# A change to a kernel

A Trainium2 kernel in raw Bass. Each change is traced through the code before it is run; then its result is given, and at the end why.

## The inputs

From the reference program:

~~~python
kernel_name = 'mk_adaln_ffn_d2_seqx_r4_87d449'
~~~

The reference program's inputs, by name, type and shape:

~~~text
x: float32 [64, 64, 1024]
cond_128: float32 [64, 128]
fside_S_0: float32 [64]
L0_cond_weight: float32 [64, 16, 9]
L0_cond_c_weight: float32 [64, 128]
L0_ffn_weight: float32 [1024, 1024]
L1_cond_W0: float32 [128, 128]
L1_cond_b0: float32 [128]
L1_cond_W1: float32 [128, 128]
L1_cond_b1: float32 [128]
L1_cond_W2: float32 [128, 8]
L1_cond_b2: float32 [8]
L1_cond_weight: float32 [8, 64, 64, 1]
L1_cond_bias_k: float32 [8, 64]
L1_ffn_W: float32 [1024, 1024]
L1_ffn_b: float32 [1024]
L1_ffn_A: float32 [1024, 32]
L1_ffn_Bmat: float32 [32, 1024]
L1_ffn_LiMEs: float32 [8, 32]
~~~

## The kernel

This version passes the check below. Parts that the changes do not touch are left out, as marked.

~~~python
from contextlib import ExitStack
import numpy as np
import concourse.bass as bass
from concourse import mybir
F32 = mybir.dt.float32
F16 = mybir.dt.float16
BF16 = mybir.dt.bfloat16
U32 = mybir.dt.uint32
I32 = mybir.dt.int32
ALU = mybir.AluOpType
ACT = mybir.ActivationFunctionType
AX = mybir.AxisListType
P = 128
# ... lines 14 to 19 left out
NT = B // 2
# ... lines 21 to 35 left out
RING = 6
ORD = 4
KEPT = NT - ORD
SAVED = NT - RING
ORDER = tuple(range(KEPT, NT)) + tuple(range(SAVED, KEPT)) + tuple(range(SAVED))
# ... lines 41 to 43 left out
W_ABS, W_BOUND, W_SUMS, W_SPLIT, W_TURN = 3, 12, 13, 14, 27
# ... lines 45 to 56 left out
def program(nc, x, x_phases, conv_taps, pack, w_nat, w_rows, w_q, mix_w, mix_rows, w_b, b_ffn, out):
    ctx = ExitStack()
    with ctx:
        ctx.enter_context(nc.allow_non_contiguous_dma(reason="small weights"))
        def sb(name, shape, dt):
            return ctx.enter_context(nc.sbuf_tensor(name, shape, dt))
        sems = {}
        def sem(name):
            if name not in sems:
                sems[name] = ctx.enter_context(nc.semaphore(name))
            return sems[name]
        def wait(eng, name, val):
            if val > 0:
                eng.wait_ge(sem(name), val)
# ... lines 71 to 84 left out
        x_in = sb("x_in", [P, 3, L], F32)
        x_ph = sb("x_ph", [P, 3, PHW], F32)
        x_split = sb("x_split", [P, 2, 2, PHW], F16)
        split_flat = x_split[:, :, :, :].rearrange("p s a n -> p (s a n)").bitcast(F32)
        x_part = split_flat[:, 0:2 * L].rearrange("p (a n) -> p a n", a=2)
        yb = sb("yb", [P, 2, 8, MB], F32)
        yv = sb("yv", [P, 8, MB], F32)
        yq_both = sb("yq_both", [P, 2, L], BF16)
        yq = yv[:, :, :].bitcast(F16).rearrange("p s (m w) -> p s m w", w=2)[:, :, :, 0]
        yqT = yq_both[:, :, :].rearrange("p a (s m) -> p a s m", s=PH)
        f_all = sb("f_all", [P, 2 * L + 8], F16)
        f_both = f_all[:, 0:2 * L].rearrange("p (a l) -> p a l", a=2)
        f16 = f_both[:, 0, :]
        abs_junk = f_all[:, L:2 * L].bitcast(BF16)
        phase_junk = f_all[:, L:2 * L + 8].bitcast(BF16)
        x1 = sb("x1", [P, 2, L], F32)
        wst = sb("wst", [P, 2, L], F32)
        wsc_b = sb("wsc_b", [P, L], F32)
        bias_b = sb("bias_b", [P, E], F32)
        x_more = sb("x_more", [P, 2, L], F32)
        row_bias = sb("row_bias", [P, L], F32)
        b_rank = row_bias[0:R, :]
        att_sets = x_more[:, 0, 0:8 * NT].rearrange("p (t s) -> p t s", s=8)
        ident = sb("ident", [P, P], F32)
# ... lines 109 to 114 stand in the diff
        pk = sb("pk", [P, PACK_W], F32)
        b_flat = sb("b_flat", [P, 256], F32)
        kw_flat = sb("kw_flat", [P, 256], F32)
        bias_flat = sb("bias_flat", [P, NL], F32)
        ybias = sb("ybias", [P, NT, GRP, 2], F32)
        agg_b = sb("agg_b", [B, CH], F32)
        mixb_row = sb("mixb_row", [NT, P], F32)
        row_ends = sb("row_ends", [NT, 3, P], F16)
        w_ends = sb("w_ends", [NL, 2, P], F16)
        b_ends = sb("b_ends", [P, 2, NL], F16)
        h0 = sb("h0", [HID, B], F32)
        h1 = sb("h1", [HID, B], F32)
        att = sb("att", [B, NK], F32)
        att_e = sb("att_e", [B, NK], F32)
        att_s = sb("att_s", [B, 4], F32)
        att_n = sb("att_n", [B, NK], F32)
        att_rep = sb("att_rep", [B, 8, NK, 2], F32)
        attT = sb("attT", [NK, B], F32)
        pair_of = sb("pair_of", [B, NT], F32)
        half_of = sb("half_of", [B, 2], F32)
        set_mask = sb("set_mask", [P, 8], F32)
        set_mask_s = sb("set_mask_s", [P, 8], F32)
        wq_max = sb("wq_max", [P, NL], F32)
        wq_scale = sb("wq_scale", [P, NL], F32)
# ... lines 139 to 147 left out
        s_exp = sb("s_exp", [P, 7], F32)
        s_up = sb("s_up", [P, 7], F32)
        s_down = sb("s_down", [P, 7], F32)
        w_sum = sb("w_sum", [P, NL], F32)
        w_max = sb("w_max", [P, 1], F32)
        w_top = sb("w_top", [1, 1], F32)
        w_exp = sb("w_exp", [P, 1], F32)
        w_up = sb("w_up", [P, 1], F32)
        w_down = sb("w_down", [P, 1], F32)
        rowmax = sb("rowmax", [P, 8], F32)
        chanmax = sb("chanmax", [8, CG], F32)
        chanmax_rep = sb("chanmax_rep", [P, PH, CG], F32)
        yscale = sb("yscale", [P, 8], F32)
        yinv = sb("yinv", [P, 8], F32)
        tok_junk = sb("tok_junk", [P, 8], F32)
        tok_scale = sb("tok_scale", [P, NT], F32)
        x_sum = sb("x_sum", [P, NT], F32)
        x_bound = sb("x_bound", [P, 2], F32)
        x_up = sb("x_up", [P, NT], F32)
        x_down = sb("x_down", [P, NT], F32)
        t_sum = sb("t_sum", [P, NT], F32)
        bound = sb("bound", [P, 2, NT], F32)
        t_up = sb("t_up", [P, NT], F32)
# ... lines 171 to 176 stand in the diff
        z_max = sb("z_max", [R, NT], F32)
        z_top = sb("z_top", [NT, 1], F32)
        z_col4 = sb("z_col4", [NT, 4], F32)
        z_both = sb("z_both", [P, 2, NT], F32)
        unscale_d, z_up = z_both[:, 0, :], z_both[:, 1, :]
        z_unit = sb("z_unit", [P, 2], F32)
        row_floor = sb("row_floor", [P, 2], F32)
        pair_down = sb("pair_down", [P, KEPT], F32)
        pair_top = sb("pair_top", [P, PAIRS], F32)
        pair_inv = sb("pair_inv", [P, KEPT], F32)
        gsm = sb("gsm", [P, 6, NJ], F32)
        gmx = sb("gmx", [P, 8], F32)
        g_top = sb("g_top", [2, 1], F32)
        gate = yb[:, 0, :, :].rearrange("p n (j e) -> p n j e", e=E)
        top8 = yv[:, 0, :].rearrange("p (j e) -> p j e", e=E)
        gateT = wsc_b[:, 0:P]
        ps = ctx.enter_context(nc.psum_tensor("ps", [P, 8 * 512], F32))
        def bank(n, k=1):
            return ps[:, n * 512:(n + k) * 512]
        ps_conv, ps_mix, ps_tr, ps_small, ps_dense = bank(0, 2), bank(2, 2), bank(4), bank(5), bank(6, 2)
        ps_trh = ps_tr.bitcast(F16)
        ps_g = bank(2, 4)
        ends_dram = nc.dram_tensor("ends_scratch", [3, NT, P], F16, kind="Internal").ap()
# ... lines 200 to 202 left out
        x2_dram = nc.dram_tensor("x2_scratch", [SAVED, P, L], F32, kind="Internal").ap()
# ... lines 204 to 261 left out
        def _(sp):
# ... lines 263 to 299 left out
            sp.dma_start(bias_b[:, :], b_ffn[0:E].rearrange("(a l) -> a l", a=1).to_broadcast([P, E])).then_inc(sem("b_loaded"), 16)
# ... lines 301 to 303 left out
            sp.dma_start(zT[64:ZW, :], aggb_dram.rearrange("(a n) -> a n", a=1).to_broadcast([ZR, NTOK])).then_inc(sem("agg_b_loaded"), 16)
# ... lines 305 to 308 left out
            def save_x2(t):
                wait(sp, "hi_ready", 2 * t + 2)
                sp.dma_start(x2_dram[t], ring[:, t % RING, :]).then_inc(sem(f"x2_moved{t % RING}"), 16)
# ... lines 312 to 342 left out
                    sp.wait_ge(sem("x1_ready"), 2 * NT)
                elif n < 6:
                    sp.wait_ge(sem("mix_ready"), 2 * NT)
                    sp.wait_ge(sem("x1sum_ready"), SPLIT)
                    sp.wait_ge(sem(f"x1_saved{n % 2}"), 16 * (NT // 2))
                elif n < NXB:
                    sp.wait_ge(sem("t_lo_ready"), 6)
                else:
                    sp.wait_ge(sem(f"xb_moved{n % NXB}"), 32 * (n // NXB))
                sp.wait_ge(sem(f"x1_saved{t % 2}"), 16 * (t // 2 + 1))
                sp.dma_start(xb(n), x1_dram[t]).then_inc(sem(f"xb_moved{n % NXB}"), 16)
            def fetch_x2(n):
                t = ORDER[n]
                if n < RING + ORD:
                    sp.wait_ge(sem("dense_ready"), 2 * (n - RING) + 2)
                else:
                    sp.wait_ge(sem("s_lo_ready"), 2 * ((n - RING - ORD) // 2 + 1))
                sp.wait_ge(sem(f"x2_moved{t % RING}"), 16 * (t // RING + 1))
                sp.dma_start(ring[:, x2_slot(n), :], x2_dram[t]).then_inc(sem(f"x2_moved{x2_slot(n)}"), 16)
            for c in range(1, NT + 3):
                if c == 3:
                    for t in range(5, SPLIT):
                        load_phases(t)
                if c >= 3 and c + LEAD + 1 < NT:
# ... lines 367 to 372 stand in the diff
                    load_x(c)
                if 0 <= c + 1 - W_ABS < NL:
                    load_w(c + 1 - W_ABS)
                if c + 2 in split_steps:
# ... lines 377 to 384 stand in the diff
                    load_t(1)
                if c == T_SCALE + 1:
                    load_t(2)
                if c == NT:
                    fetch_x1(0)
            sp.wait_ge(sem("row_parts_ready"), 2)
            sp.dma_start(rows_dram[0:2].rearrange("a (k n) -> k a n", n=P), w_ends[:, :, :]).then_inc(sem("scratch_saved"), 16)
            sp.dma_start(rows_dram[2:4].rearrange("a (p n) -> p a n", n=NL), b_ends[:, :, :]).then_inc(sem("scratch_saved"), 16)
            sp.wait_ge(sem("scratch_saved"), 48)
            for row, i in ((0, 0), (1, 1), (2, 0), (3, 2), (4, 3)):
                sp.dma_start(b_parts[3 * R + row:3 * R + row + 1, :], rows_dram[i:i + 1]).then_inc(sem("b_rows_loaded"), 16)
            for n in range(1, 6):
                fetch_x1(n)
            load_t(3)
            fetch_x2(6)
            fetch_x2(7)
            fetch_x1(6)
            fetch_x1(7)
            fetch_x2(8)
            fetch_x2(9)
            sp.wait_ge(sem("row_ends_ready"), 3)
            for i in range(3):
                sp.dma_start(ends_dram[i], row_ends[:, i, :]).then_inc(sem("scratch_saved"), 16)
# ... lines 408 to 417 left out
        def _(pe):
            mm, tr = nc.tensor.matmul, nc.tensor.transpose
            def wq_transposed(o):
# ... lines 421 to 425 left out
                for e in range(PH):
                    last = tr(bank(6 + o % 2).bitcast(F16)[:, e * P:(e + 1) * P], q[:, e, :, 0], identh[:, :])
                last.then_inc(sem("wqT_psum"), 1)
            def wq_scales_out(h):
# ... lines 430 to 434 left out
                for o in range(4 * h, 4 * h + 4):
                    last = mm(ps_mix[:, o * P:(o + 1) * P], wq_scale[:, o:o + 1].to_broadcast([P, P]), ident[:, :], start=True, stop=True)
                last.then_inc(sem("wsc_psum"), 1)
            def agg_weights(j):
# ... lines 439 to 442 left out
                for n in range(4 * j, 4 * j + 4):
                    o = n % 2 * 8 * NT
                    last = mm(agg_bank(n // 2)[:, o:o + 8 * NT], kw[:, n * P:(n + 1) * P], att_sets.rearrange("p t s -> p (t s)"), start=True, stop=True)
                last.then_inc(sem("agg_psum"), 1)
            def split_conv(t):
# ... lines 448 to 455 left out
                def part(i, g, o, k, w, view, first=False, last=False):
                    a, n = parts[i]
                    return mm(ps_conv[o, g * 2 * MB:(g + 1) * 2 * MB], conv_h[k, n, g, w.start + o.start:w.start + o.stop], xp[k, a, g, :, view],
# ... lines 459 to 472 left out
            def conv(t):
# ... lines 474 to 478 left out
                def part(g, o, k, w, view, first=False, last=False):
                    return mm(ps_conv[o, g * 2 * MB:(g + 1) * 2 * MB], conv_w[k, g, w.start + o.start:w.start + o.stop], xp[k, g, :, view],
# ... lines 481 to 494 left out
            def x_total(t):
                wait(pe, "xsum_ready", splits(t))
                wait(pe, "yinv_ready", t - LEAD)
                wait(pe, "x_scale_ready", 3 * splits(t - 1))
                top = x_sum[:, t:t + 1].bitcast(BF16)[:, 1:2]
                mm(ps_small[:, 140:141], ones_b[:, :], top, start=True, stop=True).then_inc(sem("x_total_psum"), 1)
            def batch_total(n):
                lo, hi = BATCHES[n]
                pe.wait_ge(sem("tile_sum_ready"), n + 1)
                wait(pe, "yinv_ready", hi)
                tops = t_sum[:, lo:hi].bitcast(BF16).rearrange("p (t w) -> p t w", w=2)[:, :, 1]
                mm(ps_small[:, 142:142 + hi - lo], ones_b[:, :], tops, start=True, stop=True).then_inc(sem("total_psum"), 1)
            def tokens_out(t):
# ... lines 508 to 511 left out
                for s in range(8):
                    o = 4 * (s % 2) + s // 2
                    last = tr(ps_trh[:, o * P:(o + 1) * P], yq[:, s, :], identh[:, :])
                last.then_inc(sem("yqT_psum"), 1)
            def mix(t):
# ... lines 517 to 523 left out
                for k in range(NL):
                    for j in range(2):
                        for e in range(2):
                            b, l = slice(e * CH, (e + 1) * CH), k * P + j * 64
                            last = mm(bank(2 + e)[j * 64:(j + 1) * 64, k * CH:(k + 1) * CH], x1[b, t % 2, l:l + 64], mixT[b, t, :],
                                      start=True, stop=True)
                last.then_inc(sem("mix_ready"), 2)
            def int_product(t, h, lo=0, hi=PH):
# ... lines 532 to 541 left out
                for p in range(lo, hi):
                    last = mm(acc_bank(t, h), yqT[:, t % 2, p, :], wqT[:, p, h * HALF:(h + 1) * HALF], start=p == 0, stop=p == PH - 1)
                if hi == PH:
                    last.then_inc(sem("acc_ready"), 1)
            def max_rows(t):
                wait(pe, "rowmax_ready", t + 1)
                wait(pe, "yinv_ready", t)
                wait(pe, "x_scale_ready", 3 * splits(min(t + LEAD, NT - 1)) - 2 if t >= 3 else 0)
                wait(pe, "bound_ready", len([hi for _, hi in BATCHES if hi <= t]))
                tr(ps_small[0:8, 0:P], rowmax[:, :], ident[:, :]).then_inc(sem("rowmaxT_ready"), 1)
            def max_back(t):
                wait(pe, "chanmax_ready", t + 1)
                tr(ps_small[:, 0:P], chanmax_rep[:, :, :].rearrange("p a c -> p (a c)"), ident[:, :]).then_inc(sem("max_psum"), 1)
            def z_bias_sums():
                pe.wait_ge(sem("z_w_ready"), 1)
                for n, c in ((0, 0), (1, 64)):
                    for k in range(NL):
                        last = mm(bank(7)[64:ZW, 0:1], z_w[:, k, c:c + ZR], ones16[:, 0:1],
                                  start=n == 0 and k == 0, stop=n == 1 and k == NL - 1)
                last.then_inc(sem("z_col_psum"), 1)
            def rank_pair(t):
# ... lines 563 to 574 left out
                if t < KEPT:
                    odd = x2_sums[:, s:s + 2, :, :].rearrange("p s c (a e) -> p s c a e", e=2)
                    def rows(k, group, first, end):
                        return mm(rank[group * R:group * R + R, 0:2 * P], z_f[:, k, 0:R], x2_sums[:, s:s + 2, k, :],
                                  start=first, stop=end, skip_group_check=True)
                    def experts(k, group, first, end):
                        o, cols = group * R, slice(0, P) if group == 3 else slice(2 * P, 3 * P)
                        return mm(rank[o:o + E, cols], z_f[:, k, R:ZR], odd[:, :, k, :, 1], start=first, stop=end, skip_group_check=True)
# ... lines 583 to 599 left out
                for k in range(NL):
                    mm(rank[0:ZW, 0:2 * P], z_w[:, k, :], x2_cols[:, s:s + 2, 0, k, :], start=k == 0, stop=False, skip_group_check=True)
                for k in range(NL):
                    o = 64 * (k % 2)
                    last = mm(rank[o:o + ZR, 0:2 * P], z_w[:, k, 0:ZR], x2_cols[:, s:s + 2, 1, k, :],
# ... lines 605 to 607 left out
            def logits_out(j):
# ... lines 609 to 613 left out
                return mm(ps_small[:, o:o + 2 * E], anchors[0:ZW, j, :, 1], gate_w[:, :], start=True, stop=True)
            def dense(n, h, lo=0, hi=NL):
# ... lines 616 to 627 left out
                for k in range(lo, hi):
                    for i, (a, w) in enumerate(((0, 0), (0, 1), (1, 0))):
                        last = mm(o, x2_cols[:, x2_slot(n), a, k, :], ffn_wT[:, w, k, h * HALF:(h + 1) * HALF],
# ... lines 631 to 633 left out
            def warm(n):
                for _ in range(n):
                    mm(bank(3), ones_b[:, :], ones_b[:, :].unsqueeze(1).to_broadcast([P, 4, P]), start=True, stop=True)
# ... lines 637 to 639 left out
            for g in range(GRP):
                last = mm(ps_small[:, 128 + g * B:128 + (g + 1) * B], pk[:, PACK["w_ctx"]][:, g * P:(g + 1) * P],
                          pk[:, PACK["condT"]], start=True, stop=True)
            last.then_inc(sem("ctx_psum"), 1)
            mm(bank(2)[:, 0:B], pk[:, PACK["mw0"]], pk[:, PACK["condT"]], start=True, stop=True).then_inc(sem("mlp_psum"), 1)
            warm(2)
            pe.wait_ge(sem("h_act"), 1)
            mm(bank(2)[:, 64:64 + B], pk[:, PACK["mw1"]], h0[:, :], start=True, stop=True).then_inc(sem("mlp_psum"), 1)
            warm(2)
            pe.wait_ge(sem("h_act"), 2)
            mm(bank(2)[0:B, 128:128 + NK], h1[:, :], pk[:, PACK["mw2"]], start=True, stop=True).then_inc(sem("mlp_psum"), 1)
# ... lines 651 to 653 left out
            mm(bank(3)[:, 0:NT], att_rep[:, :, :, :].rearrange("b s k e -> b (s k e)"), pair_of[:, :], start=True, stop=True).then_inc(sem("mlp_psum"), 1)
            tr(bank(2)[0:NK, 192:192 + B], att_n[:, :], ident[0:B, 0:B]).then_inc(sem("mlp_psum"), 1)
# ... lines 656 to 658 left out
            mm(bank(2)[0:B, 256:256 + CH], attT[:, :], pk[0:NK, PACK["mixb"]], start=True, stop=True).then_inc(sem("mlp_psum"), 1)
            tr(bank(2)[0:R, 384:384 + E], pk[0:E, PACK["limes"]], ident[0:E, 0:E]).then_inc(sem("mlp_psum"), 1)
# ... lines 661 to 678 left out
            int_product(0, 0)
            max_rows(2)
            int_product(0, 1)
            tokens_out(1)
            max_back(2)
            pe.wait_ge(sem("s_max_ready"), 9)
            tr(ps_small[0:9, 160:288], s_max[:, :], ident[:, :]).then_inc(sem("s_top_psum"), 1)
            conv(3)
            pe.wait_ge(sem("wqT_ready"), 7)
            int_product(1, 0, 0, 4)
            pe.wait_ge(sem("s_top_ready"), 1)
            pe.wait_ge(sem("yinv_ready"), 3)
            mm(ps_small[:, 300:309], s_top[:, 0:1].to_broadcast([9, P]), ident[0:9, 0:9], start=True, stop=True).then_inc(sem("s_top_psum"), 1)
            logits_at = {c: [] for c in range(W_BOUND + 2, NT)}
            j = 0
            for c in logits_at:
                while 2 * j + 2 <= z_done(c - 1) and len(logits_at[c]) < 2:
                    logits_at[c].append(j)
                    j += 1
            for c in range(3, NT):
                if 3 < c < SPLIT:
                    conv(c)
                elif c >= SPLIT:
# ... lines 702 to 711 stand in the diff
                    wait(pe, "yinv_ready", c)
                    for j in logits_at[c]:
                        logits_out(j)
                    int_product(c - 2, 0, 2, 4)
                elif c > 3:
                    int_product(c - 2, 0, 0, 4)
                else:
# ... lines 719 to 725 stand in the diff
                    if c == BATCHES[n][1]:
# ... lines 727 to 732 stand in the diff
                int_product(c - 2, 1, 3, 8)
                max_back(c)
                tokens_out(c - 1)
                if c % 2 == 1 and c >= 5:
                    if c == W_TURN + 2:
                        pe.wait_ge(sem("row_parts_ready"), 1)
                    rank_pair(c - 5)
                if c == W_TURN:
                    pe.wait_ge(sem("w_sum_ready"), NL)
                    tr(rank_bank(0)[0:NL, 256:256 + P], w_sum[:, :], ident[:, :]).then_inc(sem("w_top_psum"), 1)
            dense(0, 0, 0, 4)
            batch_total(2)
            mix(NT - 3)
            dense(0, 0, 4, 8)
            int_product(NT - 2, 0)
            tokens_out(NT - 1)
            int_product(NT - 2, 1)
            dense(0, 1, 0, 5)
            mix(NT - 2)
            int_product(NT - 1, 0)
            int_product(NT - 1, 1)
            dense(0, 1, 5, 8)
            rank_pair(NT - 4)
# ... lines 756 to 763 left out
            logits_out(NJ - 2)
            logits_out(NJ - 1).then_inc(sem("logits_psum"), 1)
            dense(1, 1, 5, 8)
            dense(2, 0, 0, 3)
            pe.wait_ge(sem("gmax_ready"), 2)
            tr(ps_small[0:2, 0:P], gmx[:, 0:2], ident[:, :]).then_inc(sem("g_top_psum"), 1)
            dense(2, 0, 3, 6)
            pe.wait_ge(sem("gmax_ready"), 3)
            mm(ps_small[:, 128:130], g_top[:, 0:1].to_broadcast([2, P]), ident[0:2, 0:2], start=True, stop=True).then_inc(sem("g_top_psum"), 1)
            dense(2, 0, 6, 8)
            dense(2, 1)
            dense(3, 0)
            dense(3, 1, 0, 6)
            pe.wait_ge(sem("gate_ready"), 1)
            tr(ps_g[:, 0:P], gate[:, 7, :, :].rearrange("p j e -> p (j e)"), ident[:, :]).then_inc(sem("gateT_psum"), 1)
            dense(3, 1, 6, 8)
            pe.wait_ge(sem("gateT_ready"), 1)
            for i in range(4):
                for k in range(4):
                    q = slice(k * 32, (k + 1) * 32)
                    last = mm(bank(2 + k)[0:R, i * P:(i + 1) * P], limes_n[q, i, :], gateT[q, :], start=True, stop=True)
            last.then_inc(sem("pmix_psum"), 1)
            def z_max_out():
                pe.wait_ge(sem("z_max_ready"), 4)
# ... lines 788 to 796 stand in the diff
                if n == 0:
                    pe.wait_ge(sem("b_parts_ready"), 2)
                    pe.wait_ge(sem("b_rows_loaded"), 80)
                    pe.wait_ge(sem("z_rows_loaded"), 80)
                wait(pe, "delta_added", 2 * (n - 1))
                for h in range(2):
                    last = mm(delta_bank(n, h), z_parts[:, t * P:(t + 1) * P], b_parts[:, h * HALF:(h + 1) * HALF], start=True, stop=True)
                last.then_inc(sem("delta_ready"), 1)
            def x2_part(j, i, half):
                return lambda a, k: x_home(j, i)[:, a, (4 * half + k) * P:(4 * half + k + 1) * P]
            def s_part(j, i, s):
                return lambda a, k: s_home(j, i)[:, s, a, k * P:(k + 1) * P]
            def w_part_of(row, col):
                return lambda w, k: ffn_wT[:, w, 4 * row + k, col * HALF:(col + 1) * HALF]
            def t_part(r, col):
                return lambda w, k: t_home(k)[:, w, r, col * HALF:(col + 1) * HALF]
            def product(b, left, right, fresh, first=0, n=HALF):
                for k in range(4):
                    for i, (a, w) in enumerate(((0, 0), (0, 1), (1, 0))):
                        last = mm(b[:, 0:n], left(a, k), right(w, k)[:, first:first + n], start=fresh and k == 0 and i == 0, stop=k == 3 and i == 2, skip_group_check=True)
                last.then_inc(sem("prod_ready"), 1)
            def pair(j, deltas):
                sum_a, sum_b, sum_c = pair_banks(j)
                pe.wait_ge(sem("x_lo_ready"), 2 * j + 2)
# ... lines 821 to 870 left out
        def _(act):
# ... lines 872 to 913 left out
            def scale_rows(t):
                wait(act, "yinv_ready", t + 1)
# ... lines 916 to 947 left out
            def normalized(n):
                t, s = ORDER[n], x2_slot(n)
                act.wait_ge(sem(f"x2_moved{s}"), 16 * (len(range(s, SAVED, RING)) + n // RING))
# ... lines 951 to 1019 left out
            for c in range(3, NT):
# ... lines 1021 to 1027 left out
                if c == 3:
                    act.wait_ge(sem("zeros_ready"), 1)
                    A(zT[R:64, :].rearrange("p (a e) -> p a e", e=2)[:, :, 1], z_w[R:64, 0, 0:1].to_broadcast([64 - R, NTOK // 2]), ACT.Copy).then_inc(sem("zeros_ready"), 1)
# ... lines 1031 to 1118 left out
                    normalized(ORD + 2 * j + 4)
                    normalized(ORD + 2 * j + 5)
                    x_high(j + 2)
                for n in range(stored + due // 2, stored + due):
                    store(n)
                stored += due
                if j + 2 < PAIRS:
                    s_high(j + 2)
            store(NT - 2, slice(HALF, L), 4)
            store(NT - 1, slice(HALF, L), 5)
            store(NT - 2, slice(0, HALF), 7)
            store(NT - 1, slice(0, HALF // 2), 8)
            store(NT - 1, slice(HALF // 2, HALF), 9)
            for s in range(NXB):
                act.wait_ge(sem(f"xb_moved{s}"), 32 * len(range(s, NT, NXB)) + {(NT - 2) % NXB: 16, (NT - 1) % NXB: 32}.get(s, 0))
        @block.gpsimd
        def _(pool):
            g = nc.gpsimd
            g.memset(ones_b[:, :], 1.0).then_inc(sem("ones_ready"), 1)
            g.memset(ident[:, :], 0.0).then_inc(sem("ident_zero"), 1)
            g.memset(identb[:, :], 0.0).then_inc(sem("ident_zero"), 1)
            g.memset(identh[:, :], 0.0).then_inc(sem("ident_zero"), 1)
            pool.wait_ge(sem("ident_zero"), 3)
            for m in (ident, identb, identh):
# ... lines 1143 to 1148 stand in the diff
                s = wq_nat[:, o * L:(o + 1) * L]
                g.tensor_scalar(s, s, wq_inv[:, o:o + 1], MAGIC, ALU.mult, ALU.add).then_inc(sem("wq_rounded"), 1)
            for o in range(NL):
                wq_round(o)
            def add_layer0(t, h):
                wait(pool, "f_ready", 2 * t + h + 1)
                if h == 0:
                    wait(pool, f"x_loaded{t % 3}", 16 * (t // 3 + 1))
                    wait(pool, "mix_ready", 2 * t - 2)
                    wait(pool, "x1sum_ready", min(t - 1, SPLIT))
                    wait(pool, f"x1_saved{t % 2}", 16 * (t // 2))
                s = slice(h * HALF, (h + 1) * HALF)
                g.tensor_tensor(x1[:, t % 2, s], x_in[:, t % 3, s], f16[:, s], ALU.add).then_inc(sem("x1_ready"), 1)
            def phase_low(t):
                pool.wait_ge(sem("xh_ready"), splits(t))
                g.tensor_tensor(x_split[:, (t - SPLIT) % 2, 1, :], phases(t), x_split[:, (t - SPLIT) % 2, 0, :], ALU.subtract).then_inc(sem("xl_ready"), 1)
            def w_low(k):
                pool.wait_ge(sem("w_hi_ready"), k + 1)
                g.tensor_tensor(ffn_wT[:, 1, k, :], wst[:, k % 2, :], ffn_wT[:, 0, k, :], ALU.subtract).then_inc(sem("w_lo_ready"), 1)
            def t_sums(q, ops=(0, 1, 2, 3)):
                pool.wait_ge(sem("t_scaled"), 2 * q + 2)
                r0, r1 = t_stage(q, 0), t_stage(q, 1)
                lo, hi = slice(0, HALF), slice(HALF, L)
                for i, (o, a, b) in enumerate(((r0[:, lo], r0[:, hi], r0[:, lo]), (r0[:, hi], r1[:, hi], r0[:, hi]),
# ... lines 1173 to 1229 left out
        def _(dve):
            v = nc.vector
            chain = [0]
            def link(ins):
                chain[0] += 1
                ins.then_inc(sem("vector_chain"), 1)
                dve.wait_ge(sem("vector_chain"), chain[0])
# ... lines 1237 to 1239 left out
            v.tensor_copy(gate_w[R:ZR, 0:E], ident[R:ZR, R:ZR]).then_inc(sem("gate_w_ready"), 1)
            v.memset(s_max[:, :], 0.0).then_inc(sem("s_max_zeroed"), 1)
            v.memset(chanmax_rep[:, :, :], 0.0).then_inc(sem("s_max_zeroed"), 1)
            of_pairs = ident[0:B, 0:B].rearrange("b (t e) -> b t e", e=2)
            link(v.tensor_reduce(pair_of[:, :], of_pairs, AX.X, ALU.add))
            link(v.tensor_reduce(half_of[:, :], of_pairs.rearrange("b t e -> b e t"), AX.X, ALU.add))
            link(v.tensor_reduce(set_mask[:, :].rearrange("p (g b) -> p b g", b=2), ident[:, :].rearrange("p (b g c) -> p b g c", b=2, c=CG), AX.X, ALU.add))
            def wq_maxima(o):
                dve.wait_ge(sem(f"wq_loaded{o}"), 16)
                v.tensor_reduce(wq_max[:, o:o + 1], wq_nat[:, o * L:(o + 1) * L], AX.X, ALU.max, apply_absolute_value=True).then_inc(sem("wq_max_ready"), 1)
# ... lines 1250 to 1255 left out
            def channel_bias():
                dve.wait_ge(sem("ctx_psum"), 1)
                link(v.tensor_tensor(ybias[:, :, :, :], ps_small[:, 128:128 + GRP * B].rearrange("p (g t b) -> p t g b", g=GRP, b=2),
                                     pk[:, PACK["fside"]].unsqueeze(1).unsqueeze(3).to_broadcast([P, NT, GRP, 2]), ALU.add))
            def attention_logits():
# ... lines 1261 to 1263 left out
                v.tensor_reduce(att_s[:, 0:1], att[:, :], AX.X, ALU.max, negate=True).then_inc(sem("att_logits_ready"), 1)
            def attention():
                dve.wait_ge(sem("att_exp_ready"), 1)
                link(v.tensor_reduce(att_s[:, 1:2], att_e[:, :], AX.X, ALU.add))
                link(v.reciprocal(att_s[:, 2:3], att_s[:, 1:2]))
                link(v.tensor_scalar(att_n[:, :], att_e[:, :], att_s[:, 2:3], None, ALU.mult))
                v.tensor_tensor(att_rep[:, :, :, :], att_n[:, :].unsqueeze(1).unsqueeze(3).to_broadcast([B, 8, NK, 2]),
                                half_of[:, :].unsqueeze(1).unsqueeze(1).to_broadcast([B, 8, NK, 2]), ALU.mult).then_inc(sem("att_logits_ready"), 1)
            def attention_sets():
                dve.wait_ge(sem("mlp_psum"), 4)
                v.tensor_tensor(att_sets, bank(3)[:, 0:NT].unsqueeze(2).to_broadcast([P, NT, 8]),
                                set_mask[:, :].unsqueeze(1).to_broadcast([P, NT, 8]), ALU.mult).then_inc(sem("att_logits_ready"), 1)
            def small_maxima():
# ... lines 1277 to 1281 left out
                for n, src in zip((0, 1, 2, 3, 4, 5, 7, 8), (pk[:, PACK["w8"]], pk[:, PACK["a"]], pk[0:E, PACK["limes"]], b_flat[:, :], bias_flat[:, :],
                                                             agg_b[:, :], kw_flat[:, :], wq_max[:, :])):
                    v.tensor_reduce(s_max[0:{2: E, 5: B}.get(n, P), n:n + 1], src, AX.X, ALU.max, apply_absolute_value=True).then_inc(sem("s_max_ready"), 1)
            def small_scales():
                dve.wait_ge(sem("s_top_psum"), 2)
                link(v.tensor_scalar(scal[:, 0:1], ps_small[:, 307:308], 1.0, None, ALU.mult))
                link(v.tensor_scalar(f_scal[:, 0:1], ps_small[:, 308:309], 1.01 * L * QMAX, None, ALU.mult))
                link(v.tensor_scalar(s_exp[:, :], ps_small[:, 300:307], 1e-20, None, ALU.max))
# ... lines 1290 to 1303 left out
            def conv_bias(t):
# ... lines 1305 to 1308 left out
                bias = ybias[:, t, :, :].rearrange("p g b -> p (g b)").unsqueeze(2).to_broadcast([P, 8, MB])
# ... lines 1310 to 1317 left out
            def row_max(t):
                wait(dve, "yb_ready", t + 1)
                wait(dve, "rowmaxT_ready", t)
                v.tensor_reduce(rowmax[:, :], yb[:, t % 2, :, :], AX.X, ALU.max, apply_absolute_value=True).then_inc(sem("rowmax_ready"), 1)
            def chan_max(t):
# ... lines 1323 to 1326 left out
                link(v.tensor_reduce(chanmax[:, :], ps_small[0:8, 0:P].rearrange("p (a c) -> p c a", a=PH), AX.X, ALU.max))
                v.tensor_tensor(chanmax_rep[0:8, :, :], ps_small[0:8, 0:P].rearrange("p (a c) -> p a c", a=PH),
                                chanmax[:, :].unsqueeze(1).to_broadcast([8, PH, CG]), ALU.max).then_inc(sem("chanmax_ready"), 1)
            def scales(t):
                wait(dve, "max_psum", t + 1)
                v.tensor_scalar(yscale[:, :], ps_small[:, 0:8], 1.0 / QMAX, 1e-30, ALU.mult, ALU.max).then_inc(sem("scale_ready"), 1)
                v.tensor_tensor_reduce(tok_junk[:, :], ps_small[:, 0:8], (set_mask if t < SPLIT else set_mask_s)[:, :], scale=1.0 / QMAX, scalar=0.0,
# ... lines 1334 to 1336 left out
                v.reciprocal(yinv[:, :], yscale[:, :]).then_inc(sem("yinv_ready"), 1)
# ... lines 1338 to 1345 left out
            def phase_bound(t):
                dve.wait_ge(sem("x_total_psum"), splits(t))
                v.tensor_scalar(x_bound[:, 0:1], ps_small[:, 140:141], 1e-17, None, ALU.max).then_inc(sem("x_scale_ready"), 1)
# ... lines 1349 to 1364 left out
            def batch_bound(n):
                lo, hi = BATCHES[n]
                dve.wait_ge(sem("total_psum"), n + 1)
                v.tensor_scalar(bound[:, 0, lo:hi], ps_small[:, 142:142 + hi - lo], scal[:, 0:1], 1e-20, ALU.mult, ALU.max).then_inc(sem("bound_ready"), 1)
# ... lines 1369 to 1374 left out
            def w_abs(k):
                dve.wait_ge(sem(f"w_loaded{k % 2}"), 16 * (k // 2 + 1))
                v.tensor_reduce(w_part[:, k:k + 1], wst[:, k % 2, :], AX.X, ALU.add, apply_absolute_value=True).then_inc(sem("w_abs_ready"), 1)
# ... lines 1378 to 1386 left out
            def rank_out(t):
                if t < KEPT:
# ... lines 1389 to 1396 left out
                    v.tensor_tensor(z_lo[0:R, :], rank[2 * R:3 * R, 0:2 * P], zT[64:64 + R, cols], ALU.add).then_inc(sem("vector_chain"), 1)
                    v.tensor_tensor(z_lo[R:ZR, 0:P], rank[3 * R:3 * R + E, 0:P], odd[64 + R:ZW, :], ALU.add).then_inc(sem("vector_chain"), 1)
                    dve.wait_ge(sem("vector_chain"), chain[0])
                    link(v.tensor_tensor(z_lo[0:R, :], rank[R:2 * R, 0:2 * P], z_lo[0:R, :], ALU.add))
                    v.tensor_tensor(odd[R:ZR, :], rank[2 * R:2 * R + E, 2 * P:3 * P], z_lo[R:ZR, 0:P], ALU.add).then_inc(sem("z_ready"), 1)
                    v.tensor_tensor(zT[0:R, cols], rank[0:R, 0:2 * P], z_lo[0:R, :], ALU.add).then_inc(sem("z_ready"), 1)
                    return
                for i in range(2):
# ... lines 1405 to 1409 left out
                    link(v.scalar_tensor_tensor(z_lo[:, 0:P], rank_bank(t)[64:ZW, i * P:(i + 1) * P], t_down[64:ZW, t + i:t + i + 1], zT[64:ZW, cols],
                                           ALU.mult, ALU.add))
                    v.scalar_tensor_tensor(zT[0:ZR, cols], rank_bank(t)[0:ZR, i * P:(i + 1) * P], t_down[0:ZR, t + i:t + i + 1],
                                           z_lo[:, 0:P], ALU.mult, ALU.add).then_inc(sem("z_ready"), 1)
# ... lines 1414 to 1416 left out
            def pair_scales():
                each = t_down[:, 0:KEPT].rearrange("p (j e) -> p j e", e=2)
                link(v.tensor_tensor(pair_top[:, :], each[:, :, 0], each[:, :, 1], ALU.max))
                link(v.tensor_scalar(pair_down[:, :].rearrange("p (j e) -> p j e", e=2), pair_top[:, :].unsqueeze(2).to_broadcast([P, PAIRS, 2]),
# ... lines 1421 to 1423 left out
            def row_scales():
                link(v.tensor_scalar(z_unit[:, 0:1], s_down[:, 1:2], s_down[:, 2:3], s_down[:, 3:4], ALU.mult, ALU.mult))
                link(v.tensor_scalar(z_unit[:, 0:1], z_unit[:, 0:1], 2.0 ** (TOP + 1) * 16.0 / R, None, ALU.mult))
                link(v.tensor_scalar(z_unit[:, 1:2], z_unit[:, 0:1], 2.0 ** -TOP, None, ALU.mult))
# ... lines 1428 to 1458 left out
            conv_bias(2)
            scales(1)
            row_max(2)
            dve.wait_ge(sem("wsc_psum"), 2)
            dve.wait_ge(sem("wsc_ready"), 1)
            v.tensor_copy(wsc_b[:, HALF:L], bank(3)).then_inc(sem("wsc_ready"), 1)
            small_maxima()
            chan_max(2)
            layer0(0, 0)
            dve.wait_ge(sem("s_top_psum"), 1)
            v.tensor_reduce(s_top[:, :], ps_small[0:9, 160:288], AX.X, ALU.max).then_inc(sem("s_top_ready"), 1)
            scales(2)
            layer0(0, 1)
            conv_bias(3)
            small_scales()
            for c in range(3, NT):
                if c == W_TURN + 1:
                    dve.wait_ge(sem("w_top_psum"), 3)
                if c == W_TURN + 2:
                    row_parts(w_ends, rank_bank(0)[0:NL, 256:256 + P], w_up[0:NL, 0:1])
                if SPLIT <= c + LEAD - 1 < NT:
                    scale_phases(c + LEAD - 1)
                if c >= 6 and c % 2 == 0:
# ... lines 1482 to 1496 stand in the diff
                if c == W_BOUND + 1:
                    dve.wait_ge(sem("w_top_psum"), 2)
                    link(v.tensor_scalar(w_exp[:, :], ps_small[:, 300:301], 1e-20, None, ALU.max))
                    link(v.tensor_scalar(w_exp[:, :].bitcast(U32), w_exp[:, :].bitcast(U32), EXPMASK, None, ALU.bitwise_and))
                    v.tensor_scalar(w_up[:, :].bitcast(I32), w_exp[:, :].bitcast(I32), -1.0, float((253 + TOP) << 23), ALU.mult, ALU.add).then_inc(sem("w_scale_ready"), 1)
                    v.tensor_scalar(w_down[:, :].bitcast(I32), w_exp[:, :].bitcast(I32), float(-((TOP - 1) << 23)), None, ALU.add).then_inc(sem("w_scale_ready"), 1)
                layer0(c - 2, 0)
                chan_max(c)
                if SPLIT <= c + LEAD < NT:
                    phase_scale(c + LEAD)
                for n in range(2):
                    if c == BATCHES[n][1]:
                        batch_scale(n)
                low(c - 3, 0)
                layer0(c - 2, 1)
                scales(c)
                low(c - 3, 1)
                for n in range(3):
                    if c == BATCHES[n][1] - 1:
                        batch_sums(n)
                if 0 <= c - W_ABS < NL:
                    w_abs(c - W_ABS)
                if c == 3:
# ... lines 1520 to 1523 left out
                if c == W_BOUND - 2:
                    delta_weights()
                if c == W_BOUND - 1:
                    dve.wait_ge(sem("w_abs_ready"), NL)
                    v.tensor_reduce(w_max[:, :], w_part[:, :], AX.X, ALU.max).then_inc(sem("w_max_ready"), 1)
# ... lines 1529 to 1557 left out
            logits = ps_small[:, 256:512].rearrange("p (j w e) -> p j w e", w=2, e=E)
# ... lines 1559 to 1563 left out
            link(v.tensor_tensor(h_log, h_log, bias_b[:, 0:E].unsqueeze(1).to_broadcast([P, NJ, E]), ALU.add))
            v.tensor_reduce(gmx[:, 0:1], h_log, AX.XY, ALU.max, apply_absolute_value=True).then_inc(sem("gmax_ready"), 1)
            v.tensor_reduce(gmx[:, 1:2], d_log, AX.XY, ALU.max, apply_absolute_value=True).then_inc(sem("gmax_ready"), 1)
            dve.wait_ge(sem("g_top_psum"), 1)
            v.tensor_reduce(g_top[:, :], ps_small[0:2, 0:P], AX.X, ALU.max).then_inc(sem("gmax_ready"), 1)
# ... lines 1569 to 1571 left out
            link(v.tensor_scalar(gmx[:, 4:6], ps_small[:, 128:130], 1e-6, None, ALU.max))
# ... lines 1573 to 1576 left out
            link(v.tensor_reduce(gsm[:, 0, :], lg, AX.X, ALU.max))
            v.tensor_tensor(lg, lg, gsm[:, 0, :].unsqueeze(2).to_broadcast([P, NJ, E]), ALU.subtract).then_inc(sem("gate_in_ready"), 1)
            dve.wait_ge(sem("gate_exp_ready"), 1)
            link(v.tensor_reduce(gsm[:, 1, :], ex, AX.X, ALU.add))
            link(v.reciprocal(gsm[:, 2, :], gsm[:, 1, :]))
            link(v.tensor_tensor(pr, ex, gsm[:, 2, :].unsqueeze(2).to_broadcast([P, NJ, E]), ALU.mult))
# ... lines 1583 to 1585 left out
            v.tensor_tensor(mk, pr, top8[:, :, 1:2].to_broadcast([P, NJ, E]), ALU.subtract).then_inc(sem("gate_in_ready"), 1)
# ... lines 1587 to 1590 left out
            link(v.tensor_reduce(gsm[:, 3, :], wt, AX.X, ALU.add))
            link(v.tensor_scalar(gsm[:, 4, :], gsm[:, 3, :], 1e-9, None, ALU.add))
            link(v.reciprocal(gsm[:, 5, :], gsm[:, 4, :]))
            v.tensor_tensor(gt, wt, gsm[:, 5, :].unsqueeze(2).to_broadcast([P, NJ, E]), ALU.mult).then_inc(sem("gate_ready"), 1)
            fold(2, 0)
            fold(2, 1)
            def z_product(k):
                dve.wait_ge(sem("pmix_psum"), 1)
                zk = zT[0:R, k * 1024:(k + 1) * 1024].rearrange("p (a e) -> p a e", e=2)
                v.tensor_tensor(zk, zk, ps_g[0:R, k * 512:(k + 1) * 512].unsqueeze(2).to_broadcast([R, 512, 2]), ALU.mult).then_inc(sem("z_mixed"), 1)
            def z_maxima(i, k):
                dve.wait_ge(sem("z_mixed"), i + 1)
                v.tensor_reduce(z_max[:, 8 * k:8 * k + 8], zT[0:R, k * 1024:(k + 1) * 1024].rearrange("p (t c) -> p t c", c=P),
                                AX.X, ALU.max, apply_absolute_value=True).then_inc(sem("z_max_ready"), 1)
            def ends():
                dve.wait_ge(sem("agg_b_loaded"), 32)
                v.tensor_scalar(row_ends[:, 0, :], mixb_row[:, :], z_col4[:, 3:4], None, ALU.mult).then_inc(sem("row_ends_ready"), 1)
                v.tensor_scalar(row_ends[:, 2, :], z_col4[:, 2:3].to_broadcast([NT, P]), s_down[0:NT, 4:5], None, ALU.mult).then_inc(sem("row_ends_ready"), 1)
                dve.wait_ge(sem("row_ends_ready"), 2)
                v.scalar_tensor_tensor(row_ends[:, 1, :], mixb_row[:, :], z_col4[:, 3:4], row_ends[:, 0, :], ALU.mult, ALU.subtract).then_inc(sem("row_ends_ready"), 1)
            def z_scale(k):
                zk = zT[0:R, k * 1024:(k + 1) * 1024].rearrange("p (t c) -> p t c", c=P)
                v.tensor_tensor(zk, zk, z_up[0:R, 8 * k:8 * k + 8].unsqueeze(2).to_broadcast([R, 8, P]), ALU.mult).then_inc(sem("z_scaled"), 1)
# ... lines 1614 to 1635 left out
                    dve.wait_ge(sem("pair_folded"), 7 * j + after)
                wait(dve, "delta_added", deltas)
                t = ORDER[n]
                buf = xb(n)[:, h * HALF:(h + 1) * HALF]
                v.scalar_tensor_tensor(buf, src, unscale[:, t:t + 1], buf, ALU.mult, ALU.add).then_inc(sem("pair_folded"), 1)
            fold(3, 0)
            z_product(3)
            z_maxima(0, 3)
            z_product(0)
            pair_fold(0, 0)
            z_maxima(1, 0)
            z_product(1)
            pair_fold(0, 1)
            z_maxima(2, 1)
            z_product(2)
            pair_fold(0, 2)
            z_maxima(3, 2)
            pair_fold(0, 3, after=3)
            fold(3, 1)
            pair_fold(0, 4, after=2)
            dve.wait_ge(sem("z_top_psum"), 1)
            link(v.tensor_reduce(z_top[:, :], ps_small[0:NT, 0:R], AX.X, ALU.max))
            link(v.tensor_scalar(z_top[:, :], z_top[:, :], 1e-20, None, ALU.max))
# ... lines 1659 to 1665 stand in the diff
            link(v.tensor_scalar(z_both[:, :, :].rearrange("p a t -> p (a t)"), ps_small[:, 128:128 + 2 * NT], 1.0, None, ALU.mult))
            z_scale(3)
            ends()
            pair_fold(0, 6)
            z_low(0, 3)
            pair_fold(1, 0)
            pair_fold(1, 1)
            pair_fold(1, 2)
            add_delta(0, 7)
            pair_fold(1, 3, after=3)
            add_delta(1, 7)
            pair_fold(1, 4, after=2)
            add_delta(2, 7)
            z_scale(0)
            pair_fold(1, 5, after=1)
            add_delta(3, 7)
            pair_fold(1, 6)
            for j in range(2, PAIRS - 1):
                late = j >= THREES
                n = 2 * min(j, THREES) + 3 * max(j - THREES, 0)
                own = n + 2 >= ORD + 2 * j
                pair_fold(j, 0)
                add_delta(n, 7 * j + (1 if own else 0))
# ... lines 1689 to 1767 left out
~~~

## The check

Each version is built for the chip and then run in the instruction-level simulator with its race detector on. The run must end, and the outputs must be finite and agree with the reference within bounds. A version can fail by a data race, a semaphore race, a deadlock, NaN or inf, wrong values, a read of memory that it has not written, or a refusal by the build. The simulator fills memory that was never written with NaN and refuses most reads of bytes that still belong to an earlier tile. The race detector takes semaphore waits and drains, with what follows from them, as order. Queue order serves between TensorE's matmuls and transposes, except in the row-tile case below; on another engine it does not order a compute instruction's write after an earlier compute instruction's read, whatever the distance. It also counts as data races, when nothing orders them, two engines on one PSUM bank and 32-partition quadrant, reads included; two matmuls from different row tiles of one tiling mode into one bank and quadrant; and two Pool instructions in which different Q7 cores both read or both write the same 16 partitions, the cores being counted from each operand's start partition. A wait on an engine's compute instruction covers its earlier compute instructions. Most reads of SBUF or PSUM bytes last written under another tensor's name are refused, padding included.

## Change 1, to the kernel above

~~~diff
--- before.py
+++ after.py
@@ -109,6 +109,7 @@
         identb = sb("identb", [P, P], BF16)
         identh = sb("identh", [P, P], F16)
         ones16 = sb("ones16", [P, 1], F16)
+        ones32 = sb("ones32", [P, 1], F32)
         ones_b = sb("ones_b", [P, P], BF16)
         conv_w = sb("conv_w", [P, GRP, 16 * CG], F32)
         conv_h = sb("conv_h", [P, 2, GRP, 16 * CG], F16)
@@ -171,6 +172,7 @@
         t_down = sb("t_down", [P, NT], F32)
         unscale = sb("unscale", [P, NT], F32)
         z_lo = sb("z_lo", [ZR, 2 * P], F32)
+        z_diag = z_lo[0:NT, 0:2 * NT].rearrange("p (i t) -> p i t", i=2)
         gate_w = sb("gate_w", [ZW, 2 * E], F32)
         limes_n = sb("limes_n", [P, 4, R], F32)
         b_parts = sb("b_parts", [3 * R + 5, L], F16)
@@ -367,6 +369,8 @@
                     load_phases(c + LEAD + 1)
                 if c >= 3:
                     save_x1(c - 3)
+                if c >= 4 and c - 4 < SAVED:
+                    save_x2(c - 4)
                 if c == 2:
                     load_phases(4)
                 if 3 <= c < NT:
@@ -377,8 +381,6 @@
                     load_w(NL + split_steps.index(c + 2))
                 if c + 1 in sum_steps:
                     load_ws(sum_steps.index(c + 1))
-                if c >= 4 and c - 4 < SAVED:
-                    save_x2(c - 4)
                 if c == T_SCALE - 2:
                     load_t(0)
                 if c == T_SCALE:
@@ -702,10 +704,6 @@
                     split_conv(c)
                 if c == 5:
                     z_bias_sums()
-                if c == W_BOUND + 1:
-                    pe.wait_ge(sem("w_max_ready"), 1)
-                    wait(pe, "yinv_ready", c)
-                    tr(ps_small[0:1, 160:288], w_max[:, :], ident[:, :]).then_inc(sem("w_top_psum"), 1)
                 mix(c - 3)
                 if c > W_BOUND + 1:
                     int_product(c - 2, 0, 0, 2)
@@ -719,7 +717,12 @@
                     pe.wait_ge(sem("s_scale_ready"), 1)
                 if c == W_BOUND + 1:
                     pe.wait_ge(sem("w_max_ready"), 2)
+                    wait(pe, "yinv_ready", c)
                     mm(ps_small[:, 300:301], w_top[:, 0:1].to_broadcast([1, P]), ident[0:1, 0:1], start=True, stop=True).then_inc(sem("w_top_psum"), 1)
+                if c == W_BOUND:
+                    pe.wait_ge(sem("w_max_ready"), 1)
+                    wait(pe, "yinv_ready", c)
+                    tr(ps_small[0:1, 160:288], w_max[:, :], ident[:, :]).then_inc(sem("w_top_psum"), 1)
                 if SPLIT <= c + LEAD < NT:
                     x_total(c + LEAD)
                 for n in range(2):
@@ -727,6 +730,8 @@
                         batch_total(n)
                 int_product(c - 2, 0, 4, 8)
                 int_product(c - 2, 1, 0, 3)
+                if c == W_BOUND:
+                    pe.wait_ge(sem("w_max_ready"), 2)
                 if c == W_BOUND + 1:
                     pe.wait_ge(sem("w_scale_ready"), 2)
                 max_rows(c)
@@ -788,9 +793,7 @@
                 tr(ps_small[0:NT, 0:R], z_max[:, :], ident[0:R, 0:R]).then_inc(sem("z_top_psum"), 1)
             def z_top_out():
                 pe.wait_ge(sem("z_top_ready"), 1)
-                for i in range(2):
-                    last = mm(ps_small[:, 128 + i * NT:128 + (i + 1) * NT], z_col4[:, i:i + 1].to_broadcast([NT, P]), ident[0:NT, 0:NT], start=True, stop=True)
-                last.then_inc(sem("z_top_psum"), 1)
+                mm(ps_small[:, 128:128 + 2 * NT], ones32[0:NT, :].to_broadcast([NT, P]), z_diag.rearrange("p i t -> p (i t)"), start=True, stop=True).then_inc(sem("z_top_psum"), 1)
             def delta(n):
                 t = ORDER[n]
                 pe.wait_ge(sem("z_parts_ready"), (t // 8 + 1) % 4 + 1)
@@ -1143,6 +1146,7 @@
                 g.affine_select(out=m[:, :], in_=m[:, :], compare_op=ALU.not_equal, fill=1.0, base=0,
                                 pattern=[[-1, P]], channel_multiplier=1).then_inc(sem("ident_ready"), 1)
             g.memset(ones16[:, :], 1.0)
+            g.memset(ones32[:, :], 1.0)
             g.memset(z_w[:, :, :], 0.0).then_inc(sem("zeros_ready"), 1)
             def wq_round(o):
                 pool.wait_ge(sem("wq_scaled"), 2 * o + 2)
@@ -1482,15 +1486,15 @@
                     rank_out(c - 6)
                 if c > 3:
                     conv_bias(c)
-                if c == W_BOUND + 1:
-                    dve.wait_ge(sem("w_top_psum"), 1)
-                    v.tensor_reduce(w_top[:, :], ps_small[0:1, 160:288], AX.X, ALU.max).then_inc(sem("w_max_ready"), 1)
                 row_max(c)
                 for n in range(2):
                     if c == BATCHES[n][1]:
                         dve.wait_ge(sem("total_psum"), n + 1)
                 if SPLIT <= c + LEAD < NT:
                     phase_bound(c + LEAD)
+                if c == W_BOUND:
+                    dve.wait_ge(sem("w_top_psum"), 1)
+                    v.tensor_reduce(w_top[:, :], ps_small[0:1, 160:288], AX.X, ALU.max).then_inc(sem("w_max_ready"), 1)
                 for n in range(2):
                     if c == BATCHES[n][1]:
                         batch_bound(n)
@@ -1659,7 +1663,9 @@
             link(v.tensor_scalar(z_top[:, :].bitcast(U32), z_top[:, :].bitcast(U32), EXPMASK, None, ALU.bitwise_and))
             link(v.tensor_scalar(z_col4[:, 0:1], z_top[:, :], z_unit[0:NT, 1:2], row_floor[0:NT, 1:2], ALU.mult, ALU.max))
             link(v.tensor_scalar(z_col4[:, 2:3].bitcast(I32), z_col4[:, 0:1].bitcast(I32), -1.0, float(254 << 23), ALU.mult, ALU.add))
-            v.tensor_scalar(z_col4[:, 1:2], z_col4[:, 2:3], z_unit[0:NT, 0:1], None, ALU.mult).then_inc(sem("z_top_ready"), 1)
+            link(v.tensor_scalar(z_col4[:, 1:2], z_col4[:, 2:3], z_unit[0:NT, 0:1], None, ALU.mult))
+            v.tensor_tensor(z_diag, ident[0:NT, 0:NT].unsqueeze(1).to_broadcast([NT, 2, NT]),
+                            z_col4[:, 0:2].unsqueeze(2).to_broadcast([NT, 2, NT]), ALU.mult).then_inc(sem("z_top_ready"), 1)
             link(v.tensor_scalar(z_col4[:, 3:4], z_col4[:, 2:3], w_down[0:NT, 0:1], None, ALU.mult))
             pair_fold(0, 5, after=1)
             dve.wait_ge(sem("z_top_psum"), 2)
~~~

### Trace

1. The hunks in order.
 - `ones32` [P,1] F32 is a new SBUF tensor.
 - `z_diag` is a view of `z_lo[0:NT, 0:2*NT]`.
 - SP issues `save_x2(c - 4)` right after `save_x1(c - 3)`, ahead of `load_x`, `load_w` and `load_ws`.
 - PE's transpose of `w_max` into bank 5 columns 160:288 moves from c = 13 to c = 12, after the first int_product part. The `w_top` matmul at c = 13 gains `wait(pe, "yinv_ready", c)`. A wait `w_max_ready` ≥ 2 is added at c = 12 before `max_rows`.
 - `z_top_out` becomes one matmul into bank 5 columns 128:192.
 - Pool gains a memset of `ones32`.
 - DVE's `w_top` reduce moves from c = 13 to c = 12, after `phase_bound`.
 - DVE links the `z_col4[:, 1:2]` write and adds a product into `z_diag`, which now carries `z_top_ready`.

2. Sizes. `z_maxima` covers 8 tiles for each of four k, and zT is cut into four 1024-column parts, so NT = 32. Groups `group * R` with group up to 3 give R = 32. Logits fill 256 columns as j, 2, e, so NJ·E = 128, NJ = 16 and E = 8. With ZR = R + E = 40, `z_lo` is [40, 256], and `z_diag` takes rows 0:32, columns 0:64, viewed as [32, 2, 32]. It is inside the tensor. `ones32` adds 4 bytes per partition before any padding; the total cannot be formed from the printed lines.

3. Is `ones32` written before PE reads it? The memset has no increment, but the next Pool instruction, the memset of `z_w`, increments `zeros_ready`, and later Pool work increments `wq_rounded`, `x1_ready` and `w_lo_ready`. A wait on a later Pool instruction covers the memset. `z_col4` and the zT maxima lie downstream of x1, which Pool adds, so by `z_top_ready` PE is ordered behind it through DVE.

4. Is `z_lo` free when DVE overwrites it? Its printed users are in `rank_out`: the last reads are by the instructions that increment `z_ready`. DVE queue order alone would not order the new write after those reads. Directly before the write stands `link(v.tensor_scalar(z_col4[:, 1:2], ...))`, whose wait on `vector_chain` covers every earlier DVE instruction. No printed line shows another engine reading `z_lo`, and none writes it afterwards. The write-after-read is closed by that link.

5. Does the product read finished values? Columns 0, 1 and 2 of `z_col4` are each written under `link`. The following instruction writes column 3 only, disjoint from 0:2. Both tensor inputs, `ident[0:NT, 0:NT]` and `z_col4[:, 0:2]`, start at partition 0, so the quadrant warning of the Trainium skill on VectorE does not apply. Shapes agree: [32, 2, 32] each.

6. Is the matmul the same value? out[p, i·32 + t] = Σk 1 · ident[k, t] · z_col4[k, i] = z_col4[t, i]. The old form gave z_col4[t, i] as stationary times identity. Off-diagonal products are 0 times a finite number in both. The operands are fp32, K = 32, N = 64, and the output stays within one bank. `z_top_psum` still reaches 2 after one further increment, and DVE reads 128:192 after `z_top_psum` ≥ 2. DVE's previous read of bank 5, the `z_top` reduce, is complete before `z_top_ready`.

7. SP's earlier `save_x2`. At c = 4 it waits for `hi_ready` ≥ 2, the high part of tile 0; at c = 16, ≥ 26; at c = 29, ≥ 52, the last save (t = 25). Could that high part need a load now queued behind it? Tile c − 4 passes `mix(c - 4)` on PE at trip c − 1 and `low(c - 4)` on DVE at trip c − 1. `save_x1(c - 3)` just before already waits for layer 0 of tile c − 3, DVE trip c − 1. The loads behind are `load_x(c)`, used by layer 0 of tile c at trip c + 2, and `load_w(c + 1 - W_ABS)`, used by `w_abs` at trip c + 1: at c = 4 that is w tile 2, consumed at trip 5. The split-step loads name c + 2, and sum-step loads c + 1. None feeds trip c − 1, so no cycle appears. ACT's loop lines for the high part are left out; the trip is inferred from `low`. Increments on `x2_moved` keep their own order.

8. PE at c = 12. `w_max_ready` ≥ 1 comes from DVE at the end of trip 11, after `w_abs_ready` 8 (trips 3 to 10). `yinv_ready` ≥ 12 means `scales(11)` is done, hence all DVE bank 5 reads of trip 11: `phase_bound`, `chan_max`, `scales`. Later in trip 11 the printed calls do not name bank 5. In trip 12, DVE's first printed bank 5 access is `phase_bound`, which waits for `x_total_psum`; `x_total` is behind the transpose on PE. If `phase_bound` does not run, the first is the `w_top` reduce, waiting on `w_top_psum` ≥ 1. The transpose meets no reader.

9. Does anything on PE write bank 5 during the reduce? After the transpose come `x_total` and possibly `batch_total`, then int products, then the gate `w_max_ready` ≥ 2, then `max_rows(12)`. DVE waits for `total_psum` at a batch trip and for `x_total_psum` in `phase_bound`, both before the reduce. If neither runs, nothing is written there. The collision the Trainium skill's PSUM page warns of would need `max_rows` or a later write to overtake, and the new gate blocks that. The printed int products use acc banks, likely away from bank 5.

10. Deadlock at c = 12? DVE's reduce needs PE through the transpose. PE there needs `conv(12)`, `mix(9)`, and `int_product(10, 0, 0, 4)`, all fed by DVE trip 11 or earlier. PE's gate needs DVE through `row_max(12)`, `phase_bound` and the reduce, which need `conv(12)`, `rowmaxT_ready` 12 (`max_rows(11)`) and `x_total`, all ahead of the gate. No cycle.

11. c = 13. The matmul waits for `w_max_ready` ≥ 2, already met, and for `yinv_ready` ≥ 13, so all trip 12 bank 5 reads are over. Without that wait the moved reduce would leave `scales(12)` unordered; with it the place is safe. DVE waits for `w_top_psum` ≥ 2 before reading column 300, after `phase_bound` and `batch_bound`; `max_rows(13)` waits for `w_scale_ready` ≥ 2. Logits start at c = 14, after columns 160:288 were read. The third increment of `w_top_psum` is at c = 27, so values 1, 2, 3 keep their meaning.

12. Weighing. No fault is found. The riskiest new access is the transpose at c = 12 with its reduce in bank 5; `pe.wait_ge(sem("w_max_ready"), 2)` before `max_rows` closes it, with the `yinv_ready` wait in front. Remaining doubt lies in left-out lines: ACT's high part, and unseen users of `z_lo`. The forecast is that the version passes.

Verdict before the run: it passes the check (chance of passing: 86 in 100).

### Result

The version passed the check. It also gave the right result on a Trainium2 chip.

## Why change 1 passed

A near version failed with a data race:

~~~text
PsumBankConflict: PSUM bank conflict (core 0): PE WRITE(ps) and the earlier DVE READ(ps) both use PSUM bank 5, partitions 0-31, and nothing orders them: the earlier instruction is DVE instruction #264 and engine PE is only synchronized with DVE instructions through #262.
Prior Instruction I-9123 : DVE TENSOR_TENSOR_REDUCE out=[dt.float32@tok_junk_set:[[8, 128], [1, 8]], dt.float32@tok_scale_set+12:[[32, 128], [1, 1]]] in=[dt.float32@ps_set+2560:[[4096, 128], [1, 8]], dt.float32@set_mask_s_set:[[8, 128], [1, 8]], 0, 0.007874015748031496] isa_opcode=174 verify=True op_name=TENSOR_TENSOR_REDUCE rd1_en=True subdim=0 shape=CustomDveShape.TTSS imm2=0.0 row=1 perf_max=0 stateful=False 
[cut]
~~~

From that version to this one:

~~~diff
--- before.py
+++ after.py
@@ -718,4 +718,5 @@
                 if c == W_BOUND + 1:
                     pe.wait_ge(sem("w_max_ready"), 2)
+                    wait(pe, "yinv_ready", c)
                     mm(ps_small[:, 300:301], w_top[:, 0:1].to_broadcast([1, P]), ident[0:1, 0:1], start=True, stop=True).then_inc(sem("w_top_psum"), 1)
                 if c == W_BOUND:
~~~

The fragile place is the `w_top` matmul into bank 5, column 300, at c = 13. Before the change, the `w_max` transpose stood earlier in that same trip with `wait(pe, "yinv_ready", c)`, and so held back the matmul too. The change moves the transpose to c = 12, where its wait asks only for 12. DVE's `scales(12)` still reads `ps_small[:, 0:8]` after that, and the wait `w_max_ready` ≥ 2 is met by the `w_top` reduce, which comes before `scales(12)`.

The near version lacks the added wait. Its message names a DVE TENSOR_TENSOR_REDUCE with `set_mask_s` and `tok_scale_set+12`, which is `scales(12)`, read in bank 5, with PE ordered only through #262 and the read at #264. The PE write is not identified in the printed part of the message. The only line that differs stands directly before the `w_top` matmul, and in trip 13 `x_total` and `max_rows` carry their own waits for `yinv_ready` ≥ 13, so it is the `w_top` matmul.

With `wait(pe, "yinv_ready", c)` at c = 13, PE waits for the reciprocal that ends `scales(12)`, and that covers the earlier reduce. The rule is in the message and the check, and the PSUM skill page agrees: TensorE writing and VectorE reading one bank and quadrant must be ordered, whatever the columns.

The DVE reduce that reads the moved transpose is ordered before the PE write of `max_rows(12)` by the new `w_max_ready` ≥ 2 gate.

The trace in hindsight. The forecast was right. Step 11 decided it: "Without that wait the moved reduce would leave `scales(12)` unordered" is what the near version's message shows. Steps 8 and 9 close the transpose at c = 12. The message also settles one branch left open in steps 8 and 9: `set_mask_s` at t = 12 shows SPLIT is at most 12, so `x_total` and `phase_bound` run in trip 12 if c + LEAD < NT. Step 7 rested on left-out ACT lines for `hi_ready`, step 9 on the unprinted `acc_bank`, and step 4 on unseen users of `z_lo`; the pass settles these doubts for the check, and the chip run gave the right result.

To carry over. When an instruction that carries a semaphore wait is moved to an earlier trip, check what its old wait also ordered for the instructions left behind on that engine, here a PE write into a PSUM bank that DVE still reads at other columns.
